# A change to a kernel

A Trainium2 kernel in raw Bass. Each change is traced through the code before it is run; then its result is given, and at the end why.

## The inputs

From the reference program:

~~~python
kernel_name = 'mk_gnn_preln_d4_gnn_r16_031f81'
~~~

The reference program's inputs, by name, type and shape:

~~~text
x: float32 [6250, 128]
src: int32 [100000]
dst: int32 [100000]
edge_attr_128: float32 [100000, 128]
L0_gnn_w1: float32 [128, 128]
L0_gnn_b1: float32 [128]
L0_gnn_w2: float32 [128, 128]
L0_gnn_b2: float32 [128]
L1_gnn_Wq: float32 [128, 128]
L1_gnn_bq: float32 [128]
L1_gnn_Wk: float32 [128, 128]
L1_gnn_bk: float32 [128]
L1_gnn_Wv: float32 [128, 128]
L1_gnn_bv: float32 [128]
L1_gnn_We: float32 [128, 128]
L1_gnn_Wskip: float32 [128, 128]
L1_gnn_bskip: float32 [128]
L1_gnn_Wbeta: float32 [384, 1]
L1_gnn_ln_gamma: float32 [128]
L1_gnn_ln_beta: float32 [128]
L2_gnn_W_neigh1: float32 [128, 128]
L2_gnn_b_neigh1: float32 [128]
L2_gnn_W_self1: float32 [128, 128]
L2_gnn_b_self1: float32 [128]
L2_gnn_W_neigh2: float32 [128, 128]
L2_gnn_b_neigh2: float32 [128]
L2_gnn_W_self2: float32 [128, 128]
L2_gnn_b_self2: float32 [128]
L3_gnn_W_src: float32 [128, 128]
L3_gnn_b_src: float32 [128]
L3_gnn_W_dst: float32 [128, 128]
L3_gnn_b_dst: float32 [128]
L3_gnn_W_edge: float32 [256, 128]
L3_gnn_b_edge: float32 [128]
L3_gnn_W_gate: float32 [384, 3]
L3_gnn_b_gate: float32 [3]
~~~

## The kernel

This version passes the check below. Parts that the changes do not touch are left out, as marked.

~~~python
import numpy as np
import concourse.bass as bass
from concourse import mybir
from contextlib import ExitStack, contextmanager
P = 128
NODES, EDGES, D = 6250, 100000, 128
HEADS = 8
HEAD_DIM = D // HEADS
BLOCKS = -(-NODES // P)
TAIL = NODES - (BLOCKS - 1) * P
TILES = -(-EDGES // P)
STEPS_MAX = TILES + BLOCKS - 1
# ... lines 13 to 18 left out
PAIRS = -(-TILES // 2)
# ... lines 20 to 25 left out
VBLOCKS = -(-(NODES + PAIRS + 1) // P)
VSTEPS = VBLOCKS + BLOCKS - 1
# ... lines 28 to 45 left out
GROUP = 7
GROUPS = BLOCKS // GROUP
# ... lines 48 to 64 left out
EPS = 1e-5
# ... lines 66 to 76 left out
BIASES = """L0_b2 L1_bq L1_bk L1_bv L1_bskip L1_gamma L1_beta L1_Wbeta_out L1_Wbeta_skip
# ... lines 78 to 96 left out
def pair_loop(engine, count, step):
    with engine.Fori(0, count // 2) as i:
        for s in range(2):
            step(i * 2 + s, s)
    for n in range(count // 2 * 2, count):
        step(n, n % 2)
class Chain:
    def __init__(self, engine, sem):
        self.engine, self.sem, self.count, self.turn = engine, sem, 0, None
    def after(self, instruction):
        instruction.then_inc(self.sem, 1)
        self.count += 1
        self.engine.wait_ge(self.sem, self.count if self.turn is None else self.turn + self.count)
# ... lines 110 to 118 left out
def program(nc, a, out):
    F32, I32, BF16 = mybir.dt.float32, mybir.dt.int32, mybir.dt.bfloat16
    ALU, ACT, AX = mybir.AluOpType, mybir.ActivationFunctionType, mybir.AxisListType
    PE, DVE, SP, ACTIVATION = (mybir.EngineType.PE, mybir.EngineType.DVE, mybir.EngineType.SP,
                               mybir.EngineType.Activation)
    ds = bass.ds
    with ExitStack() as ctx:
# ... lines 126 to 154 left out
        acc_flat = sb("acc", [P, BLOCKS * ATT_W])
        def by_block(flat, n=BLOCKS, width=D):
            return flat[:, 0:n * width].rearrange("p (b f) -> p b f", f=width)
        x, h, t, w, acc = (by_block(v) for v in (x_flat, h_flat, t_flat, w_flat, acc_flat))
        stat = sb("stat", [P, 8, BLOCKS])
        dinv, half_dinv, half_dinv2, inv_deg, root_deg = (
            sb(n, [P, BLOCKS]) for n in ("dinv", "half_dinv", "half_dinv2", "inv_deg", "root_deg"))
        logits_flat = sb("logits", [P, 2 * BLOCKS * 4])
# ... lines 163 to 189 left out
        w_logit = sb("w_logit", [P, 8])
# ... lines 191 to 222 left out
        halves = part(attr_t_flat, 0, (BLOCKS, 6))
# ... lines 224 to 243 left out
        before = sb("before", [P, CHUNKS], I32)
# ... lines 245 to 308 left out
        def sem(name):
            if name not in sems:
                sems[name] = ctx.enter_context(nc.semaphore(name))
            return sems[name]
# ... lines 313 to 322 left out
        def weight(name):
            return weights_once[:, WEIGHTS_ONCE.index(name), :] if name in WEIGHTS_ONCE else weights[:, WEIGHTS.index(name), :]
# ... lines 325 to 423 left out
        def pairs_dve(dve, chain):
# ... lines 425 to 452 left out
            nc.vector.tensor_tensor(v_begun, v_tops.unsqueeze(1).broadcast_to((P, PAIR_CHUNKS, VBLOCKS)),
                                    pair_small[:, 5, :].unsqueeze(2).broadcast_to((P, PAIR_CHUNKS, VBLOCKS)), ALU.is_ge).then_inc(sem("asked"), 1)
# ... lines 455 to 595 left out
        def v_steps_dve(dve, chain):
# ... lines 597 to 607 left out
            nc.vector.scalar_tensor_tensor(col(V_COUNT), col(V_LAST), 1.0, col(V_FIRST), ALU.add, ALU.subtract).then_inc(sem("asked"), 1)
            dve.wait_ge(sem("answered"), ANSWERED.index("v_summed") + 1)
            chain.after(nc.vector.tensor_tensor(col(V_START), banks(4)[:, 2 * BLOCKS:2 * BLOCKS + 1], col(V_COUNT), ALU.subtract))
            nc.vector.tensor_tensor(col(V_LEAD), col(V_FIRST), col(V_START), ALU.subtract).then_inc(sem("asked"), 1)
# ... lines 612 to 665 left out
        def split_act(act, j, source):
            def high(g):
                act.wait_ge(sem("source_ready"), j * GROUPS + g + 1)
                nc.scalar.activation(group(xs, g)[:, :, 0:D], group(source, g), ACT.Copy).then_inc(sem("high_ready"), 1)
            def middle(g):
                act.wait_ge(sem("left_ready"), j * GROUPS + g + 1)
                nc.scalar.activation(group(xs, g)[:, :, D:2 * D], group(left_over, g), ACT.Copy).then_inc(sem("middle_ready"), 1)
# ... lines 673 to 677 left out
        def split_dve(dve, j, source, make):
            def left(g):
                dve.wait_ge(sem("high_ready"), j * GROUPS + g + 1)
                nc.vector.tensor_tensor(group(left_over, g), group(source, g), group(xs, g)[:, :, 0:D], ALU.subtract).then_inc(sem("left_ready"), 1)
            def low(g):
                dve.wait_ge(sem("middle_ready"), j * GROUPS + g + 1)
                dve.wait_ge(sem("left_ready"), j * GROUPS + g + 1)
                nc.vector.tensor_tensor(group(xs, g)[:, :, 2 * D:SPLIT], group(left_over, g), group(xs, g)[:, :, D:2 * D],
                                        ALU.subtract).then_inc(sem("xs_ready"), 1)
# ... lines 687 to 693 left out
        def dense_pe(pe, j):
            def multiply(v, s, turn, first=False):
                wait(pe, sem("y_ready"), j * VBLOCKS + v - 1)
                at = banks(s)[:, 0:SPLIT]
                for hf in range(2):
                    pe.wait_ge(adj_in[2 * s + hf], 16 * (turn + j * (VBLOCKS // 2) + 1))
# ... lines 700 to 705 left out
            def combine(s, n, block):
                pe.wait_ge(sem("hot_v_ready"), j * VSTEPS + s + 1)
                if not isinstance(s, int) or s >= STEP_RING:
                    pe.wait_ge(sem("sum_added"), s + (j * VSTEPS - STEP_RING + 1))
                nc.tensor.matmul(combined(n), hot_v[:, n % STEP_RING, :], one(y, block), start=True, stop=True).then_inc(sem("summed"), 1)
            def combine_pair(v, first, n, blocks):
                pe.wait_ge(sem("y_ready"), v + j * VBLOCKS)
                for e in range(PAIR_STEPS):
                    combine(first + e, n + e, blocks[e])
            blocks = registers(PE, v_row, 0, PAIR_STEPS * (PEELED - LATER_V), VBLOCKS - 1)
# ... lines 716 to 719 left out
            with pe.Fori(PEELED // 2, VBLOCKS // 2) as i:
                blocks = registers(PE, v_row, i * 4 - 2 * LATER_V, 2 * PAIR_STEPS, VBLOCKS - 1)
                for s in range(2):
                    multiply(i * 2 + s, s, i)
# ... lines 724 to 738 stand in the diff
                dve.wait_ge(sem("y_high"), j * VBLOCKS + v + 1)
                dve.sem_inc(sem("turn"), 1)
                nc.vector.tensor_tensor(one(y, v), one(y, v), banks(s)[:, D:2 * D], ALU.add).then_inc(sem("y_middle"), 1)
                dve.wait_ge(sem("y_middle"), j * VBLOCKS + v + 1)
                dve.sem_inc(sem("turn"), 1)
                nc.vector.tensor_tensor(one(y, v), one(y, v), banks(s)[:, 2 * D:SPLIT], ALU.add).then_inc(sem("y_ready"), 1)
            def make_hots(first, n):
                for e in range(PAIR_STEPS):
                    nc.vector.tensor_tensor(hot_v[:, (n + e) % STEP_RING, :], iota[:], rel_v[:, ds(first + e, 1)].broadcast_to((P, P)),
                                            ALU.is_equal).then_inc(sem("hot_v_ready"), 1)
            def add_pair(first, n, blocks):
                for e in range(PAIR_STEPS):
                    dve.wait_ge(sem("summed"), j * VSTEPS + first + (e + 1))
                    wait(dve, sem("sum_added"), j * VSTEPS + first + e)
                    nc.vector.tensor_tensor(one(acc, blocks[e]), one(acc, blocks[e]), combined(n + e), ALU.add).then_inc(sem("sum_added"), 1)
            for v in range(LATER_V):
                take(v, v % 2)
            make_hots(0, 0)
            blocks = registers(DVE, b_row, 0, PAIR_STEPS, BLOCKS - 1)
            take(LATER_V, LATER_V % 2)
            make_hots(PAIR_STEPS, PAIR_STEPS)
            add_pair(0, 0, blocks)
            def turn(i, behind=lambda v: None):
                blocks = registers(DVE, b_row, i * 4 - 2 * LATER_V, 2 * PAIR_STEPS, BLOCKS - 1)
                for s in range(2):
                    take(i * 2 + s, s)
                    add_pair(i * 4 + (2 * s - 2 * LATER_V), 2 * s - 2 * LATER_V, blocks[2 * s:])
                    make_hots(i * 4 + (2 * s - 2 * LATER_V + PAIR_STEPS), 2 * s - 2 * LATER_V + PAIR_STEPS)
                    behind(i * 2 + s)
            def complete_at(v):
                dve.wait_ge(sem("sum_added"), j * VSTEPS + 2 * (v - LATER_V) + PAIR_STEPS)
                complete(v - EARLY_FROM)
            turns = (VBLOCKS if complete is None else EARLY_FROM) // 2
            with dve.Fori((LATER_V + 1) // 2, turns) as i:
                turn(i)
            for i in range(turns, VBLOCKS // 2):
                turn(i, complete_at)
            blocks = registers(DVE, b_row, VSTEPS - PAIR_STEPS, PAIR_STEPS, BLOCKS - 1)
            add_pair(VSTEPS - PAIR_STEPS, VSTEPS - PAIR_STEPS, blocks)
            dve.wait_ge(sem("sum_added"), (j + 1) * VSTEPS)
        def group(v, g):
            return v[:, ds(g * GROUP, GROUP), :]
        def group_nodes(v, g):
            return v[:, ds(g * GROUP, GROUP)].unsqueeze(2).broadcast_to((P, GROUP, D))
        LEFT_RING = 3
        left_ring = [part(work, (2 + k) * GROUP * D, (GROUP, D)) for k in range(LEFT_RING)]
        def split_products_act(act, j, products, ahead=lambda g: None):
            def high(g):
                nc.scalar.activation(group(xs, g)[:, :, 0:D], products.output(act, g, 0), ACT.Copy).then_inc(sem("high_ready"), 1)
            def middle(g):
                act.wait_ge(sem("left_ready"), j * GROUPS + g + 1)
                nc.scalar.activation(group(xs, g)[:, :, D:2 * D], left_ring[g % LEFT_RING], ACT.Copy).then_inc(sem("middle_ready"), 1)
# ... lines 791 to 802 left out
        def split_products_dve(dve, j, products):
            def left(g):
                dve.wait_ge(sem("high_ready"), j * GROUPS + g + 1)
                nc.vector.tensor_tensor(left_ring[g % LEFT_RING], products.output(dve, g, 0), group(xs, g)[:, :, 0:D],
                                        ALU.subtract).then_inc(sem("left_ready"), 1)
                dve.wait_ge(sem("left_ready"), j * GROUPS + g + 1)
                dve.sem_inc(sem("g_used"), 1)
            def low(g):
                dve.wait_ge(sem("middle_ready"), j * GROUPS + g + 1)
                nc.vector.tensor_tensor(group(xs, g)[:, :, 2 * D:SPLIT], left_ring[g % LEFT_RING], group(xs, g)[:, :, D:2 * D],
                                        ALU.subtract).then_inc(sem("xs_ready"), 1)
            for g in range(GROUPS):
                left(g)
                products.outputs[1][2](g, products.output(dve, g, 1)).then_inc(sem("g_used"), 1)
# ... lines 817 to 819 left out
        class Products:
# ... lines 821 to 830 left out
            def copy(self, act, g):
                act.wait_ge(sem("g_t"), self.src0 + g + 1)
                nc.scalar.activation(self.turned(g), banks(0, 2)[:, 0:GROUP * P].rearrange("p (b f) -> p b f", f=P),
                                     self.function).then_inc(sem("g_t_copied"), 1)
            def act(self, act, ahead=lambda g: None):
                ahead(0)
                ahead(1)
                for g in range(GROUPS):
                    self.copy(act, g)
                    if g + 2 < GROUPS:
                        ahead(g + 2)
            def pe(self, pe, sums=0):
                def turn(g):
                    pe.wait_ge(sem(self.event), g + 1)
                    wait(pe, sem("g_t_copied"), self.src0 + g)
                    for j in range(GROUP):
                        last = nc.tensor.transpose(banks(0, 2)[:, j * P:(j + 1) * P], self.source[:, g * GROUP + j, :], ident[:])
                    last.then_inc(sem("g_t"), 1)
                def multiply(g):
                    pe.wait_ge(sem("g_t_copied"), self.src0 + (g + 1 if self.event is not None else 0))
                    for o, (matrix, columns, _) in enumerate(self.outputs):
                        wait(pe, sem("g_used"), self.out0 + max(self.number(g, o) - OUT_SETS + 1, 0))
                        pe.sem_inc(sem("turn"), 1)
                        for j in range(GROUP):
                            last = nc.tensor.matmul(self.place(g, o)[:, j, 0:columns], self.turned(g)[:, j, :], matrix, start=True, stop=True)
                        last.then_inc(sem("g_out"), 1)
                if self.event is None:
                    for g in range(GROUPS):
                        multiply(g)
                    return
                turn(0)
                for g in range(GROUPS):
                    if g + 1 < GROUPS:
                        turn(g + 1)
                    if g == 0:
                        wait(pe, sem("sum_added"), sums)
                    multiply(g)
# ... lines 868 to 873 left out
                    take(g, self.output(dve, g, o)).then_inc(sem("g_used"), 1)
# ... lines 875 to 879 left out
        def with_bias(target, name):
            return lambda g, src: nc.vector.tensor_tensor(group(target, g), src, bias(name, GROUP), ALU.add)
        def onto(target):
            return lambda g, src: nc.vector.tensor_tensor(group(target, g), group(target, g), src, ALU.add)
        def onto_scaled(target, source, by, g):
            for j in range(GROUP):
                b = g * GROUP + j
# ... lines 887 to 893 stand in the diff
            wide = b_logit[:].unsqueeze(1).broadcast_to((P, GROUP, 8))
            nc.vector.tensor_tensor(group(logits_src, g), src[:, :, 0:4], wide[:, :, 0:4], ALU.add)
            return nc.vector.tensor_tensor(group(logits_dst, g), src[:, :, 4:8], wide[:, :, 4:8], ALU.add)
        def take_skip(g, src):
            return nc.vector.tensor_scalar(stat[:, 6, ds(g * GROUP, GROUP)], src[:, :, 0], b_skip_beta[:], None, ALU.add)
        p_l0 = Products("l0_ready", acc, [(weight("L0_w1"), D, take_l0)], ACT.Relu)
        p_qkv = Products("qkv_ready", h, [(weight("L1_Wk"), D, with_bias(acc, "L1_bk")), (weight("L1_Wv"), D, with_bias(w, "L1_bv"))],
                         turned=lambda g: group(t, g))
        p_q = Products(None, h, [(weight("L1_Wskip"), D, with_bias(h, "L1_bskip")), (w_skip_beta[:], 1, take_skip),
# ... lines 903 to 923 stand in the diff
                b = g * GROUP + j
# ... lines 925 to 941 stand in the diff
                    b = g * GROUP + j
                    last = nc.scalar.activation(target[:, ds(b, 1), :].rearrange("p b f -> p (b f)"),
                                                source[:, ds(b, 1), :].rearrange("p b f -> p (b f)"), function,
# ... lines 945 to 952 stand in the diff
        ATT_TURN0 = TURN0[ATT_PASS]
        RING2 = 2
        def part_weights(k, i, r):
# ... lines 956 to 961 left out
        UNROLLED = STRETCH_PARTS[0] // PARTS
        STORE_BACK, LOAD_BACK, WEIGHT_BACK, WEIGH_BACK, HOT_BACK, SUM_BACK, ADD_BACK = 3, 29, 30, 31, 31, 32, 33
# ... lines 964 to 984 left out
        def part_of(k, i, r, back):
            at = FIRST_PART[k] + r - back
            n = i * PARTS + at
            if isinstance(n, int):
                of = stretch_of(max(n, 0))
            else:
                of = k if back < UNROLLED * PARTS else k - 1
# ... lines 992 to 1026 left out
        def att_sp(sp, k):
            def step(i, r):
# ... lines 1029 to 1034 left out
                m, of, turn, rm = part_of(k, i, r, LOAD_BACK)
# ... lines 1036 to 1079 left out
        def weighed(engine, of, turn, r):
            engine.wait_ge(sem("exp_ready"), FIRST_PIECE[of + 1])
            engine.wait_ge(value_in[r], 32 * (turn + FIRST_PART[of] // PARTS + 1))
# ... lines 1083 to 1088 left out
        def att_pool(pool):
            pool.wait_ge(sem("table_out"), KV_TABLE)
            pool.wait_ge(sem("g_out"), p_qkv.out0 + p_qkv.number(GROUPS, 0))
# ... lines 1092 to 1100 left out
        def weights_act(act, m, of, turn, r):
            wait(act, sem("win_done"), (m - PARTS + 1) * U)
            act.sem_inc(sem("turn"), 1)
            act.wait_ge(sem("exp_ready"), FIRST_PIECE[of + 1])
            nc.scalar.activation(msg_att[:, r * U:(r + 1) * U, D:ATT_W], part_weights(of, turn, r), ACT.Copy).then_inc(sem("msg_weights"), 1)
        def hot_act(act, m, r):
# ... lines 1107 to 1109 left out
            nc.scalar.activation(hot_sum[:, r * U:(r + 1) * U, :], banks(1), ACT.Relu, bias=1.0, scale=-1.0).then_inc(sem("hot_by_act"), 1)
# ... lines 1111 to 1115 left out
        def att_act(act, k):
            def copy(n, r):
# ... lines 1118 to 1121 left out
                nc.scalar.activation(hot_t[:, r % RING2], banks(1), ACT.Relu, bias=1.0, scale=-1.0).then_inc(sem("att_copied"), 1)
            def step(i, r):
# ... lines 1124 to 1131 left out
                m, of, turn, rm = part_of(k, i, r, WEIGHT_BACK)
# ... lines 1133 to 1156 left out
        def job_act(act, k, name, g):
            piece = slice(g * U * P, (g + 1) * U * P)
            target, source = {
# ... lines 1160 to 1170 left out
            nc.scalar.activation(target, source, ACT.Copy).then_inc(sem("job_copied"), 1)
# ... lines 1172 to 1176 left out
        def tail_act(act):
            act.wait_ge(sem("exp_ready"), FIRST_PIECE[STRETCHES])
            for m in range(TAIL_PART, ALL_PARTS):
# ... lines 1180 to 1184 left out
                nc.scalar.activation(tail_hot(m).rearrange("p u n -> p (u n)"), banks(6 + m % TAIL_HOTS), ACT.Relu, bias=1.0, scale=-1.0).then_inc(sem("hot_by_act"), 1)
        def att_pe(pe, k):
# ... lines 1187 to 1230 left out
            def step(i, r):
                p = i * PARTS + r if k and isinstance(i, int) else None
                n, of, local, _ = part_of(k, i, r, 0)
# ... lines 1234 to 1243 left out
                m, of, local, rm = part_of(k, i, r, HOT_BACK)
# ... lines 1245 to 1285 left out
        def att_dve(dve, chain, k):
# ... lines 1287 to 1320 left out
            def step(i, r, pair=0, half=0):
                n, of, turn, rn = part_of(k, i, r, 2)
# ... lines 1323 to 1325 left out
                m, of, turn, rm = part_of(k, i, r, WEIGH_BACK)
# ... lines 1327 to 1456 left out
        def take_max(dve, chain, k):
            for g in range(RUN_PARTS[k]):
                dve.wait_ge(sem("job_copied"), job_number(k, "back", g) + 1)
                piece = slice(g * U * P, (g + 1) * U * P)
                nc.vector.tensor_tensor(scores[k % 2][:, piece], scores[k % 2][:, piece], resets_all[:, piece], ALU.subtract).then_inc(sem("turn_used"), 1)
# ... lines 1462 to 1470 left out
        def beta_act(act):
            act.wait_ge(sem("beta_dve"), 1)
            nc.scalar.activation(stat[:, 1, :], stat[:, 0, :], ACT.Exp, scale=-1.0).then_inc(sem("beta_exp"), 1)
        def att_end_dve(dve, chain):
            sums = by_block(acc_flat, BLOCKS, ATT_W)
            rz = part(edge_flat, 0, (BLOCKS, HEADS))
            def by_head(v, g):
                return group(v, g)[:, :, 0:D].rearrange("p b (h d) -> p b h d", h=HEADS)
            def normalise(g):
                nc.vector.tensor_tensor(by_head(w, g), by_head(sums, g), group(rz, g).unsqueeze(3).broadcast_to((P, GROUP, HEADS, HEAD_DIM)),
                                        ALU.mult).then_inc(sem("att_out"), 1)
            def weigh_out(g):
                dve.wait_ge(sem("att_out"), g + 1)
                nc.vector.tensor_tensor(group(h, g), group(w, g), bias("L1_Wbeta_out", GROUP), ALU.mult).then_inc(sem("out_weighed"), 1)
            def sum_out(g):
                dve.wait_ge(sem("out_weighed"), g + 1)
                nc.vector.tensor_reduce(stat[:, 0, ds(g * GROUP, GROUP)], group(h, g), AX.X, ALU.add).then_inc(sem("beta_out"), 1)
            chain.after(nc.vector.tensor_scalar(rz, sums[:, :, D:ATT_W], 0.5, None, ALU.max))
            chain.after(nc.vector.reciprocal(rz, rz))
# ... lines 1490 to 1497 left out
            nc.vector.tensor_tensor(stat[:, 0, :], stat[:, 0, :], stat[:, 6, :], ALU.add).then_inc(sem("beta_dve"), 1)
            dve.wait_ge(sem("h_moved"), 32)
            for g in range(GROUPS):
                nc.vector.tensor_tensor(group(t, g), group(t, g), group(w, g), ALU.subtract).then_inc(sem("mix_out"), 1)
            dve.wait_ge(sem("beta_exp"), 1)
            chain.after(nc.vector.tensor_scalar(stat[:, 1, :], stat[:, 1, :], 1.0, None, ALU.add))
            chain.after(nc.vector.reciprocal(stat[:, 2, :], stat[:, 1, :]))
            dve.sem_inc(sem("beta_dve"), 1)
            with chain.loop(GROUPS, 1) as g:
                dve.wait_ge(sem("mix_scaled"), g + 1)
# ... lines 1508 to 1514 stand in the diff
            def shift_rows(g):
                dve.wait_ge(sem("att_weighted"), g + 1)
                nc.vector.tensor_tensor(group(w, g), group(w, g), bias("L1_beta", GROUP), ALU.add).then_inc(sem("att_affine"), 1)
            def onto_x(g):
                dve.wait_ge(sem("att_affine"), g + 1)
                nc.vector.scalar_tensor_tensor(group(x, g), group(w, g), 0.0, group(x, g), ALU.max, ALU.add).then_inc(sem("x_mixed"), 1)
# ... lines 1521 to 1531 left out
        def scale_nodes(act, g, target, factor, event):
            for j in range(GROUP):
                b = g * GROUP + j
                at = target[:, ds(b, 1), :].rearrange("p b f -> p (b f)")
                last = nc.scalar.activation(at, at, ACT.Copy, scale=factor(b))
            last.then_inc(sem(event), 1)
        def mix_act(act):
            act.wait_ge(sem("beta_dve"), 2)
            with act.Fori(0, GROUPS) as g:
                act.wait_ge(sem("mix_out"), g + 1)
                act.sem_inc(sem("turn"), 1)
                scale_nodes(act, g, t, lambda b: stat[:, 2, ds(b, 1)], "mix_scaled")
# ... lines 1544 to 1548 left out
        def gate_pool(pool):
            for g in (GROUPS - 2, GROUPS - 1):
                pool.wait_ge(*gate_stored(g))
            pool.wait_ge(sem("g_out"), p_gate.out0 + p_gate.number(GROUPS, 0))
# ... lines 1553 to 1559 left out
        def gate_act(act):
# ... lines 1561 to 1563 left out
            def copy(i, r):
# ... lines 1565 to 1567 left out
                nc.scalar.activation(hot_t[:, r % RING2], banks(0), ACT.Relu, bias=1.0, scale=-1.0).then_inc(sem("gate_copied"), 1)
                if not isinstance(i, int) or i:
                    act.wait_ge(sem("win_done"), gate_sums.done0 + U * ((i - 1) * PARTS + r + 1))
                nc.scalar.activation(hot[:, r * U:(r + 1) * U, :], banks(1), ACT.Relu, bias=1.0, scale=-1.0).then_inc(sem("gate_copied"), 1)
# ... lines 1572 to 1606 left out
        def gate_dve(dve, chain):
            def logits(i, r):
# ... lines 1609 to 1616 left out
                nc.vector.tensor_tensor(z, z, gate_max[r % RING2].unsqueeze(2).broadcast_to((P, U, 4)),
                                        ALU.subtract).then_inc(sem("gate_in"), 1)
            def gates(i, r):
# ... lines 1620 to 1623 left out
                nc.vector.reciprocal(gate_max[r % RING2], gate_sum[r % RING2]).then_inc(sem("gate_step"), 1)
# ... lines 1625 to 1643 left out
            with dve.Fori(0, GROUPS) as g:
                nc.vector.tensor_tensor(group(sums, g), group(sums, g), group(sums2, g), ALU.add).then_inc(sem("gates_summed"), 1)
            with chain.loop(GROUPS, 1) as g:
# ... lines 1647 to 1652 left out
                nc.vector.tensor_tensor(group(x, g), at, group(w, g), ALU.add).then_inc(sem("out_ready"), 1)
# ... lines 1654 to 1659 left out
        def gate_end_pool(pool):
            sums = by_block(acc_flat, BLOCKS, GATE_W)
            with pool.Fori(0, GROUPS) as g:
# ... lines 1663 to 1668 left out
                pool.tensor_tensor(group(w, g), group(w, g), group(x, g), ALU.add).then_inc(sem("gate2_part"), 1)
# ... lines 1670 to 1685 left out
        def derived_dve(dve, chain):
# ... lines 1687 to 1690 left out
            def add(into, other, op=ALU.add):
                target = biases[:, BIASES.index(into), :]
# ... lines 1693 to 1711 left out
        def _(sp):
# ... lines 1713 to 1757 left out
            for g in range(GROUPS):
                sp.wait_ge(sem("g_used"), p_qkv.out0 + p_qkv.number(g, 1) + 1)
                for k, source in enumerate((acc, w)):
                    sp.dma_start(blocks_of(node_rows(tab_kv)[:, :, k * D:(k + 1) * D], g), blocks_of(source, g)).then_inc(sem("table_out"), 16)
            sp.wait_ge(sem("window_in"), 16 * 2)
            att_sp_begin(sp)
            sp.wait_ge(sem("g_used"), p_q.out0 + p_q.number(GROUPS, 0))
# ... lines 1765 to 1770 left out
            with nc.allow_non_contiguous_dma(reason="four logits of each node"):
                for g in range(GROUPS):
                    sp.wait_ge(sem("g_used"), p_gate.out0 + p_gate.number(g, 2) + 1)
                    for columns, source in ((slice(0, D), acc), (slice(D, KV), h), (slice(KV, GATE_ROW), logits_src)):
                        sp.dma_start(blocks_of(node_rows(tab_gate)[:, :, columns], g), blocks_of(source, g)).then_inc(gate_stored(g)[0], 16)
# ... lines 1776 to 1821 left out
            gate_pool(pool)
            gate_end_pool(pool)
        @block.scalar
# ... lines 1825 to 1831 stand in the diff
            dense_act(act, 0)
# ... lines 1833 to 1857 stand in the diff
        def _(pe):
            pe.wait_ge(sem("tiles_compared"), 1)
            for c in range(TILE_CHUNKS):
# ... lines 1861 to 1876 left out
                    last = nc.tensor.transpose(ps[:, at:at + P], edge_f[k][:, c, :], ident[:])
            last.then_inc(sem("rows_t"), 1)
            derived_pe(pe)
# ... lines 1880 to 1886 stand in the diff
            for k in range(STRETCHES):
                att_pe(pe, k)
            tail_pe(pe)
            p_sage1.pe(pe)
# ... lines 1891 to 1897 stand in the diff
        @block.vector
        def _(dve):
            chain = Chain(dve, sem("dve_chain"))
# ... lines 1901 to 1922 left out
            chain.after(nc.vector.tensor_tensor(tile_ends[:, 0, :], blk[:, 1, :], blk[:, 0, :], ALU.subtract))
            chain.after(nc.vector.tensor_scalar(setup[:, 1, :], tile_ends[:, 0, :], 1.0, None, ALU.add))
            chain.after(nc.vector.tensor_tensor_scan(setup[:, 2, :], setup[:, 1, :], setup[:, 3, :], 0.0, ALU.add, ALU.add))
            chain.after(nc.vector.tensor_tensor(setup[:, 2, :], setup[:, 2, :], setup[:, 1, :], ALU.subtract))
            chain.after(nc.vector.tensor_tensor(setup[:, 4, :], setup[:, 0, :], setup[:, 2, :], ALU.subtract))
            chain.after(nc.vector.tensor_copy(setup[:, 5, 0:1], setup[:, 4, 0:1]))
            chain.after(nc.vector.tensor_tensor(setup[:, 5, 1:TILES], setup[:, 4, 1:TILES], setup[:, 4, 0:TILES - 1], ALU.subtract))
# ... lines 1930 to 1938 left out
            chain.after(nc.vector.tensor_scalar(step_i[:, 2, :], step_f[:, 0, :], float(P), -float(P), ALU.mult, ALU.add))
            dve.sem_inc(sem("step_tables"), 1)
            same_dve(dve, chain, FIRST_BATCHES, BATCHES)
# ... lines 1942 to 1948 stand in the diff
                chain.after(nc.vector.tensor_tensor(next_rows[:, of_group, :], next_rows_i[:, of_group, :],
                                                    node_no[:, of_group].unsqueeze(2).broadcast_to((P, GROUP, P)), ALU.is_le))
                chain.after(nc.vector.tensor_reduce(up_to[:, of_group], next_rows[:, of_group, :], AX.X, ALU.add))
            chain.after(nc.vector.scalar_tensor_tensor(up_to, full_tiles, float(P), up_to, ALU.mult, ALU.add))
            nc.vector.tensor_scalar(up_to, up_to, float(EDGES), None, ALU.min).then_inc(sem("up_to"), 1)
            deg = stat[:, 0, :]
            dve.wait_ge(sem("up_to_before"), 1)
            chain.after(nc.vector.tensor_tensor(deg, up_to, banks(7)[:, 0:BLOCKS], ALU.subtract))
            chain.after(nc.vector.tensor_scalar(inv_deg[:], deg, 1.0, None, ALU.max))
            chain.after(nc.vector.reciprocal(inv_deg[:], inv_deg[:]))
            nc.vector.tensor_scalar(stat[:, 3, :], deg, 1.0, None, ALU.add).then_inc(sem("var_ready"), 1)
            chain.after(nc.vector.tensor_scalar(root_deg[:], deg, 1.0, None, ALU.add))
            rsqrt_dve(dve, chain, 1, dinv[:])
# ... lines 1962 to 1971 left out
            chain.after(nc.vector.tensor_tensor(edge_f[REL], edge_f[LAST], base, ALU.subtract))
# ... lines 1973 to 1995 left out
            chain.after(nc.vector.tensor_scalar(half_dinv[:], dinv[:], 0.5, None, ALU.mult))
            chain.after(nc.vector.tensor_tensor(half_dinv2[:], half_dinv[:], dinv[:], ALU.mult))
# ... lines 1998 to 2008 left out
            def scaled_rows(g):
                dve.wait_ge(sem("h0_ready"), g + 1)
                nc.vector.tensor_tensor(group(acc, g), group(t, g), group_nodes(dinv[:], g), ALU.mult).then_inc(sem("source_ready"), 1)
            split_dve(dve, 0, acc, scaled_rows)
            chain.after(nc.vector.tensor_tensor(t, t, by_node(root_deg[:]), ALU.mult))
            chain.after(nc.vector.tensor_tensor(acc, acc, t, ALU.add))
            dense_dve(dve, 0)
            def second_rows(g):
# ... lines 2017 to 2029 stand in the diff
                    if k < GROUPS:
                        nc.vector.tensor_tensor(group(x, k), group(x, k), group(h, k), ALU.add).then_inc(sem("x_added"), 1)
# ... lines 2032 to 2034 left out
            dve.sem_inc(sem("win_added"), TURN)
            for k in range(STRETCHES):
# ... lines 2037 to 2043 stand in the diff
            chain.after(nc.vector.tensor_tensor(x, x, bias("L2_bn2"), ALU.add))
            def first_layer(g):
                onto_scaled(t, lambda j: acc[:, g * GROUP + j, :], inv_deg, g).then_inc(sem("h3_ready"), 1)
            dense_dve(dve, 2, first_layer)
            first_layer(EARLY_GROUPS)
            split_products_dve(dve, 3, p_sage2)
            chain.after(nc.vector.memset(acc_flat[:, 0:BLOCKS * D], 0.0))
            def second_layer(g):
# ... lines 2052 to 2060 stand in the diff
                dve.wait_ge(*gate_stored(g))
                dve.sem_inc(sem("turn"), 1)
                for flat in (acc_flat, h_flat):
                    nc.vector.tensor_copy(flat[:, ds(g * GROUP * D, GROUP * D)], zero_col.broadcast_to((P, GROUP * D))).then_inc(sem("gate_zeroed"), 1)
            for g in range(GROUPS):
                p_gate.outputs_dve(dve, g)
                if g:
                    zero(g - 1)
            zero(GROUPS - 1)
            p_gate_dst.dve(dve)
            gate_dve(dve, chain)
def kernel(**inputs):
# ... lines 2073 to 2075 left out
    src, dst, attr = v["src"], v["dst"], v["edge_attr_128"]
    pad = TILES * P - EDGES
    dst_tiles = np.concatenate([dst, np.full(pad + P, NO_NODE, dst.dtype)]).reshape(TILES + 1, P)
    src_tiles = np.concatenate([src, np.zeros(pad, src.dtype)]).reshape(TILES, P)
# ... lines 2080 to 2082 left out
    stacked = {"L0_w1": v["L0_w1"], "L0_w2t": v["L0_w2"].T, "L1_Wq": v["L1_Wq"], "L1_Wk": v["L1_Wk"], "L1_Wv": v["L1_Wv"],
               "L1_We": v["L1_We"], "L1_Wskip": v["L1_Wskip"], "L2_Wn1t": v["L2_W_neigh1"].T, "L2_Ws1t": v["L2_W_self1"].T,
               "L2_Wn2t": v["L2_W_neigh2"].T, "L2_Ws2t": v["L2_W_self2"].T, "L3_Wsrc": v["L3_W_src"], "L3_Wdst": v["L3_W_dst"],
# ... lines 2086 to 2091 left out
    arrays = {
# ... lines 2093 to 2104 left out
        "bias_cols": np.stack([v["L0_b1"], v["L3_b_src"], v["L3_b_dst"], v["L3_b_edge"]], axis=1),
# ... lines 2106 to 2115 left out
~~~

## The check

Each version is built for the chip and then run in the instruction-level simulator with its race detector on. The run must end, and the outputs must be finite and agree with the reference within bounds. A version can fail by a data race, a semaphore race, a deadlock, NaN or inf, wrong values, a read of memory that it has not written, or a refusal by the build. The simulator fills memory that was never written with NaN and refuses most reads of bytes that still belong to an earlier tile.

## Change 1, to the kernel above

~~~diff
--- before.py
+++ after.py
@@ -724,15 +724,23 @@
                     combine_pair(i * 2 + s, i * 4 + (2 * s - 2 * LATER_V), 2 * s - 2 * LATER_V, blocks[2 * s:])
             blocks = registers(PE, v_row, VSTEPS - PAIR_STEPS, PAIR_STEPS, VBLOCKS - 1)
             combine_pair(VBLOCKS, VSTEPS - PAIR_STEPS, VSTEPS - PAIR_STEPS, blocks)
-        def dense_act(act, j):
+        def dense_act(act, j, behind_sums=None):
             def high(v, s):
                 act.wait_ge(sem("adj_used"), j * HALVES + v * 2 + 2)
                 act.sem_inc(sem("turn"), 1)
                 nc.scalar.activation(one(y, v), banks(s)[:, 0:D], ACT.Copy).then_inc(sem("y_high"), 1)
-            pair_loop(act, VBLOCKS, high)
+            if behind_sums is None:
+                pair_loop(act, VBLOCKS, high)
+                return
+            pair_loop(act, NORM_AT + 1 - (NORM_AT + 1) % 2, high)
+            for v in range(NORM_AT + 1 - (NORM_AT + 1) % 2, VBLOCKS):
+                high(v, v % 2)
+                if v == NORM_AT + 1:
+                    behind_sums()
         BLOCK_BEHIND = LATER_V + (BEHIND + 1) // 2
         EARLY_GROUPS = GROUPS - 1
         EARLY_FROM = VBLOCKS - EARLY_GROUPS
+        NORM_AT = EARLY_FROM + GROUPS // 2
         assert EARLY_FROM % 2 == 0 and (EARLY_GROUPS * GROUP - 1) + BLOCK_BEHIND <= EARLY_FROM
         def dense_dve(dve, j, complete=None):
             def take(v, s):
@@ -887,7 +895,7 @@
                 last = nc.vector.scalar_tensor_tensor(target[:, b, :], source(j), by[:, b:b + 1], target[:, b, :], ALU.mult, ALU.add)
             return last
         def take_l0(g, src):
-            return onto_scaled(x, lambda j: src[:, j, :], half_dinv, g)
+            return nc.vector.tensor_tensor(group(x, g), group(x, g), src, ALU.add)
         def take_queries(g, src):
             return nc.vector.scalar_tensor_tensor(group(t, g), src, 1.0 / HEAD_DIM ** 0.5, bias("L1_bq", GROUP), ALU.mult, ALU.add)
         def take_logits(g, src):
@@ -903,21 +911,23 @@
                                  (weight("L1_Wq"), D, take_queries)], turned=lambda g: group(t, g))
         p_sage1 = Products("h2_ready", acc, [(weight("L2_Wn1t"), D, None), (weight("L2_Ws1t"), D, with_bias(t, "L2_bn1"))])
         p_sage2 = Products("h3_ready", t, [(weight("L2_Wn2t"), D, None), (weight("L2_Ws2t"), D, onto(x))], ACT.Relu)
-        p_gate = Products("gate_ready", h, [(weight("L3_Wsrc"), D, with_bias(acc, "L3_b_src")), (w_logit[:], 8, take_logits),
+        p_gate = Products("gate_ready", acc, [(weight("L3_Wsrc"), D, with_bias(acc, "L3_b_src")), (w_logit[:], 8, take_logits),
                                             (weight("L3_Wedge_src"), D, lambda g, src: nc.vector.tensor_copy(group(h, g), src))],
                           turned=lambda g: group(t, g))
         p_gate_dst = Products(None, h, [(weight("L3_Wedge_dst"), D, with_bias(w, "L3_b_edge")), (weight("L3_Wdst"), D, with_bias(t, "L3_b_dst"))],
                               turned=lambda g: group(t, g))
-        def root_act(act, m):
+        NORM_GROUPS = GROUPS // 2 + 1
+        NORM_FIRST, NORM_LATER = slice(0, NORM_GROUPS * GROUP), slice(NORM_GROUPS * GROUP, BLOCKS)
+        def root_act(act, m, of=slice(0, BLOCKS)):
             act.wait_ge(sem("var_ready"), m + 1)
-            nc.scalar.activation(stat[:, 4, :], stat[:, 3, :], ACT.Sqrt).then_inc(sem("root_ready"), 1)
-        def rsqrt_dve(dve, chain, m, result):
+            nc.scalar.activation(stat[:, 4, of], stat[:, 3, of], ACT.Sqrt).then_inc(sem("root_ready"), 1)
+        def rsqrt_dve(dve, chain, m, result, of=slice(0, BLOCKS)):
             dve.wait_ge(sem("root_ready"), m + 1)
-            chain.after(nc.vector.reciprocal(stat[:, 5, :], stat[:, 4, :]))
-            chain.after(nc.vector.tensor_tensor(stat[:, 6, :], stat[:, 5, :], stat[:, 5, :], ALU.mult))
-            chain.after(nc.vector.tensor_tensor(stat[:, 6, :], stat[:, 6, :], stat[:, 3, :], ALU.mult))
-            chain.after(nc.vector.tensor_scalar(stat[:, 6, :], stat[:, 6, :], -0.5, 1.5, ALU.mult, ALU.add))
-            chain.after(nc.vector.tensor_tensor(result, stat[:, 5, :], stat[:, 6, :], ALU.mult))
+            chain.after(nc.vector.reciprocal(stat[:, 5, of], stat[:, 4, of]))
+            chain.after(nc.vector.tensor_tensor(stat[:, 6, of], stat[:, 5, of], stat[:, 5, of], ALU.mult))
+            chain.after(nc.vector.tensor_tensor(stat[:, 6, of], stat[:, 6, of], stat[:, 3, of], ALU.mult))
+            chain.after(nc.vector.tensor_scalar(stat[:, 6, of], stat[:, 6, of], -0.5, 1.5, ALU.mult, ALU.add))
+            chain.after(nc.vector.tensor_tensor(result, stat[:, 5, of], stat[:, 6, of], ALU.mult))
         late_halves = part(logits_flat, 0, (BLOCKS, 6))
         def norm_stats(source, g, halves=halves):
             for j in range(GROUP):
@@ -925,17 +935,21 @@
                 last = nc.vector.bn_stats(halves[:, ds(b, 1), :].rearrange("p b k -> p (b k)"),
                                           source[:, ds(b, 1), :].rearrange("p b f -> p (b f)"))
             last.then_inc(sem("stats_done"), 1)
-        def norm_end(dve, chain, norm, m, halves=halves):
-            dve.wait_ge(sem("stats_done"), GROUPS * (norm + 1))
-            mean_even, sq_even, mean_odd, sq_odd = (halves[:, :, k] for k in (1, 2, 4, 5))
-            chain.after(nc.vector.tensor_tensor(stat[:, 0, :], mean_even, mean_odd, ALU.subtract))
-            chain.after(nc.vector.tensor_tensor(stat[:, 2, :], sq_even, sq_odd, ALU.add))
-            chain.after(nc.vector.tensor_tensor(stat[:, 0, :], stat[:, 0, :], stat[:, 0, :], ALU.mult))
-            chain.after(nc.vector.tensor_scalar(stat[:, 2, :], stat[:, 2, :], 1.0 / D, EPS, ALU.mult, ALU.add))
-            nc.vector.scalar_tensor_tensor(stat[:, 3, :], stat[:, 0, :], 0.25, stat[:, 2, :], ALU.mult, ALU.add).then_inc(sem("var_ready"), 1)
-            chain.after(nc.vector.tensor_tensor(stat[:, 1, :], mean_even, mean_odd, ALU.add))
-            rsqrt_dve(dve, chain, m, stat[:, 7, :])
-            nc.vector.scalar_tensor_tensor(stat[:, 2, :], stat[:, 1, :], -0.5, stat[:, 7, :], ALU.mult, ALU.mult).then_inc(sem("norm_ready"), 1)
+        def norm_vars(dve, chain, stats, halves=halves, of=slice(0, BLOCKS)):
+            dve.wait_ge(sem("stats_done"), stats)
+            mean_even, sq_even, mean_odd, sq_odd = (halves[:, of, k] for k in (1, 2, 4, 5))
+            chain.after(nc.vector.tensor_tensor(stat[:, 0, of], mean_even, mean_odd, ALU.subtract))
+            chain.after(nc.vector.tensor_tensor(stat[:, 2, of], sq_even, sq_odd, ALU.add))
+            chain.after(nc.vector.tensor_tensor(stat[:, 0, of], stat[:, 0, of], stat[:, 0, of], ALU.mult))
+            chain.after(nc.vector.tensor_scalar(stat[:, 2, of], stat[:, 2, of], 1.0 / D, EPS, ALU.mult, ALU.add))
+            nc.vector.scalar_tensor_tensor(stat[:, 3, of], stat[:, 0, of], 0.25, stat[:, 2, of], ALU.mult, ALU.add).then_inc(sem("var_ready"), 1)
+            chain.after(nc.vector.tensor_tensor(stat[:, 1, of], mean_even, mean_odd, ALU.add))
+        def norm_scales(dve, chain, m, of=slice(0, BLOCKS)):
+            rsqrt_dve(dve, chain, m, stat[:, 7, of], of)
+            nc.vector.scalar_tensor_tensor(stat[:, 2, of], stat[:, 1, of], -0.5, stat[:, 7, of], ALU.mult, ALU.mult).then_inc(sem("norm_ready"), 1)
+        def norm_end(dve, chain, stats, m, halves=halves, of=slice(0, BLOCKS)):
+            norm_vars(dve, chain, stats, halves, of)
+            norm_scales(dve, chain, m, of)
         def norm_rows(norm, source, function, event):
             def rows_of(act, g, target):
                 for j in range(GROUP):
@@ -945,8 +959,8 @@
                                                 bias=stat[:, 2, ds(b, 1)], scale=stat[:, 7, ds(b, 1)])
                 last.then_inc(sem(event), 1)
             return rows_of
-        def norm_act(act, norm, source, target, function, event):
-            act.wait_ge(sem("norm_ready"), norm + 1)
+        def norm_act(act, norm, ready, source, target, function, event):
+            act.wait_ge(sem("norm_ready"), ready)
             with act.Fori(0, GROUPS) as g:
                 norm_rows(norm, source, function, event)(act, g, target)
         TAIL_PART = ALL_PARTS - SUM_LAG
@@ -1508,7 +1522,7 @@
                 dve.sem_inc(sem("turn"), 1)
                 chain.after(nc.vector.tensor_tensor(group(w, g), group(w, g), group(t, g), ALU.add))
                 norm_stats(w, g)
-            norm_end(dve, chain, 2, 3)
+            norm_end(dve, chain, 3 * GROUPS, 4)
             def scale_rows(g):
                 dve.wait_ge(sem("att_normed"), g + 1)
                 nc.vector.tensor_tensor(group(w, g), group(w, g), bias("L1_gamma", GROUP), ALU.mult).then_inc(sem("att_weighted"), 1)
@@ -1825,7 +1839,7 @@
         def _(act):
             counts_act(act)
             root_act(act, 0)
-            norm_act(act, 0, x, t, ACT.Relu, "h0_ready")
+            norm_act(act, 0, 1, x, t, ACT.Relu, "h0_ready")
             root_act(act, 1)
             node_ends_act(act)
             split_act(act, 0, acc)
@@ -1833,25 +1847,34 @@
             split_act(act, 1, acc)
             dense_act(act, 1)
             p_l0.act(act)
-            root_act(act, 2)
+            root_act(act, 2, NORM_FIRST)
             act.wait_ge(sem("norm_ready"), 2)
-            p_qkv.act(act, lambda g: norm_rows(1, x, ACT.Relu, "qkv_ready")(act, g, h))
+            def qkv_rows(g):
+                if g == NORM_GROUPS:
+                    root_act(act, 3, NORM_LATER)
+                    act.wait_ge(sem("norm_ready"), 3)
+                norm_rows(1, x, ACT.Relu, "qkv_ready")(act, g, h)
+            p_qkv.act(act, qkv_rows)
             for k in range(STRETCHES):
                 att_act(act, k)
             tail_act(act)
             beta_act(act)
             mix_act(act)
-            root_act(act, 3)
-            norm_act(act, 2, w, w, ACT.Identity, "att_normed")
             root_act(act, 4)
-            act.wait_ge(sem("norm_ready"), 4)
+            norm_act(act, 2, 4, w, w, ACT.Identity, "att_normed")
+            root_act(act, 5)
+            act.wait_ge(sem("norm_ready"), 5)
             split_products_act(act, 2, p_sage1, lambda g: norm_rows(3, x, ACT.Relu, "h2_ready")(act, g, acc))
             dense_act(act, 2)
             split_products_act(act, 3, p_sage2)
-            dense_act(act, 3)
-            root_act(act, 5)
-            act.wait_ge(sem("norm_ready"), 5)
-            p_gate.act(act, lambda g: norm_rows(4, x, ACT.Relu, "gate_ready")(act, g, h))
+            dense_act(act, 3, lambda: root_act(act, 6, NORM_FIRST))
+            act.wait_ge(sem("norm_ready"), 6)
+            def gate_norm_rows(g):
+                if g == NORM_GROUPS:
+                    root_act(act, 7, NORM_LATER)
+                    act.wait_ge(sem("norm_ready"), 7)
+                norm_rows(4, x, ACT.Relu, "gate_ready")(act, g, acc)
+            p_gate.act(act, gate_norm_rows)
             gate_act(act)
             gate_end_act(act)
         @block.tensor
@@ -1880,7 +1903,7 @@
             pe.wait_ge(sem("cols_ready"), 1)
             dense_pe(pe, 0)
             dense_pe(pe, 1)
-            p_l0.pe(pe)
+            p_l0.pe(pe, 2 * VSTEPS)
             p_qkv.pe(pe)
             p_q.pe(pe)
             pe.wait_ge(sem("g_used"), p_q.out0 + p_q.number(GROUPS, 0))
@@ -1891,7 +1914,7 @@
             dense_pe(pe, 2)
             p_sage2.pe(pe, 3 * VSTEPS)
             dense_pe(pe, 3)
-            p_gate.pe(pe)
+            p_gate.pe(pe, 4 * VSTEPS)
             p_gate_dst.pe(pe)
             pe.wait_ge(sem("g_used"), p_gate_dst.out0 + p_gate_dst.number(GROUPS, 0))
             gate_pe(pe)
@@ -1942,7 +1965,7 @@
             dve.wait_ge(sem("x_in"), 32)
             with dve.Fori(0, GROUPS) as g:
                 norm_stats(x, g)
-            norm_end(dve, chain, 0, 0)
+            norm_end(dve, chain, GROUPS, 0)
             for g in range(GROUPS):
                 of_group = slice(g * GROUP, (g + 1) * GROUP)
                 dve.wait_ge(sem("next_in"), 16 * BLOCKS)
@@ -2017,13 +2040,17 @@
                 nc.vector.tensor_tensor(group(acc, g), group(acc, g), group_nodes(half_dinv2[:], g), ALU.mult).then_inc(sem("source_ready"), 1)
             split_dve(dve, 1, acc, second_rows)
             chain.after(nc.vector.tensor_tensor(acc, acc, t, ALU.add))
-            dense_dve(dve, 1)
-            dve.sem_inc(sem("l0_ready"), GROUPS)
+            def halved(g):
+                nc.vector.tensor_tensor(group(acc, g), group(acc, g), group_nodes(half_dinv[:], g), ALU.mult).then_inc(sem("l0_ready"), 1)
+            dense_dve(dve, 1, halved)
+            halved(EARLY_GROUPS)
             def l0_stats(g):
                 dve.wait_ge(sem("g_used"), p_l0.out0 + g + 1)
                 norm_stats(x, g)
+                if g == NORM_GROUPS - 1:
+                    norm_end(dve, chain, GROUPS + NORM_GROUPS, 2, of=NORM_FIRST)
             p_l0.dve(dve, behind=l0_stats)
-            norm_end(dve, chain, 1, 2)
+            norm_end(dve, chain, 2 * GROUPS, 3, of=NORM_LATER)
             p_qkv.dve(dve)
             def residual(g):
                 for k in ((0, 1) if g == 0 else (g + 1,)):
@@ -2037,7 +2064,7 @@
                 att_dve(dve, chain, k)
             tail_dve(dve, chain)
             att_end_dve(dve, chain)
-            norm_end(dve, chain, 3, 4)
+            norm_end(dve, chain, 4 * GROUPS, 5)
             dve.sem_inc(sem("dense_open"), 2)
             split_products_dve(dve, 2, p_sage1)
             chain.after(nc.vector.memset(acc_flat[:, 0:BLOCKS * D], 0.0))
@@ -2052,9 +2079,13 @@
                 onto_scaled(x, lambda j: acc[:, g * GROUP + j, :], inv_deg, g).then_inc(sem("mean_added"), 1)
                 dve.wait_ge(sem("mean_added"), g + 1)
                 norm_stats(x, g, late_halves)
+                if EARLY_FROM + g == NORM_AT:
+                    norm_vars(dve, chain, 4 * GROUPS + NORM_GROUPS, late_halves, NORM_FIRST)
+                if EARLY_FROM + g == NORM_AT + 1:
+                    norm_scales(dve, chain, 6, NORM_FIRST)
             dense_dve(dve, 3, second_layer)
             second_layer(EARLY_GROUPS)
-            norm_end(dve, chain, 4, 5, late_halves)
+            norm_end(dve, chain, 5 * GROUPS, 7, late_halves, NORM_LATER)
             zero_col = small[:, 0, 10 * U:10 * U + 1]
             chain.after(nc.vector.memset(zero_col, 0.0))
             def zero(g):
~~~

### Trace

1. The diff, hunk by hunk.
 - `dense_act` gains `behind_sums`; `NORM_AT` is new.
 - `take_l0` becomes a plain add of PSUM `src` onto `x`.
 - `p_gate` source moves from `h` to `acc`; `NORM_FIRST` and `NORM_LATER` are new.
 - `root_act` and `rsqrt_dve` take a column slice of `stat`.
 - `norm_end` is split into `norm_vars` and `norm_scales`, with an explicit stats count; `norm_act` takes `ready`.
 - The attention norm becomes m=4, residual 5, gate 6 and 7, l0 2 and 3.
 - ACT: `qkv_rows`, `gate_norm_rows`, and a root inside the fourth dense pass.
 - PE: `p_l0.pe(pe, 2 * VSTEPS)` and `p_gate.pe(pe, 4 * VSTEPS)`.
 - DVE: `halved` as the completion of dense pass 1; norms inside `l0_stats` and `second_layer`.

2. Constants. BLOCKS = 49, GROUPS = 7, TILES = 782, PAIRS = 391. VBLOCKS = ceil(6642/128) = 52 and VSTEPS = 100. EARLY_GROUPS = 6, EARLY_FROM = 46, NORM_AT = 49, NORM_GROUPS = 4. NORM_FIRST is 0:28 and NORM_LATER 28:49.

3. Do the counts agree? `stats_done` ends its phases at 7, 14, 21, 28, 35. The waits are 7; 11 and 14; 21; 28; 32 and 35, each matching the groups already given to `norm_stats`. `var_ready`: m=0 first norm, m=1 degree, m=2,3 l0, 4 attention, 5 residual, 6,7 gate. ACT calls roots 0 to 7 in that order, each waiting m+1, and DVE waits `root_ready` m+1. `norm_ready` gets 1 to 7; ACT waits 1, 2, 3, 4, 5, 6, 7. All consistent.

4. Does l0's mid-phase norm hang? DVE stops in `l0_stats(3)` at `root_ready` 3, and ACT issues root 2 only after all seven `p_l0` copies. Copy 6 needs PE `turn(6)`, which follows `multiply(4)`. That waits for `g_used` at out0 + 5 - OUT_SETS. `l0_stats(3)` itself has waited for out0 + 4, so even OUT_SETS = 1 suffices. Closed.

5. Does the later half of qkv hang? DVE waits `root_ready` 4 before any qkv output is used. ACT order is ahead 0, 1, copy 0, ahead 2, copy 1, ahead 3, copy 2, ahead 4, where root 3 sits. Copy 2 needs `turn(2)`, which follows `multiply(0)` only. Its outputs 0 and 1 ask for max(number - OUT_SETS + 1, 0), zero for two or more sets, and every l0 use is past. No cycle.

6. The same for the gate has three outputs, so `multiply(0)` asks for number 2. With OUT_SETS = 3 that is 0; with 2 it would be 1 and would hang. The constant is left out. The transposes take `banks(0, 2)`, and an output of 7*128 fp32 is 3584 bytes, two banks; the six remaining banks hold three sets. The Trainium skill's "PSUM — Partial Sum Buffer" gives eight banks of 2 KiB per partition. Nothing printed contradicts three, so no hang is shown.

7. Does the root inside dense pass 3 deadlock? ACT runs v = 0..49 in the pair loop, then `high(50)`, root 6, `high(51)`. DVE at v=49 calls `second_layer(3)` with `norm_vars`, needing nothing of v=50; that sets `var_ready` 7. DVE `take(50)` needs only `high(50)`. Then `second_layer(4)` runs `norm_scales`, waiting for `root_ready` 7, which ACT gives before `high(51)`. `take(51)` follows. Closed by that order.

8. Are `stat` rows raced? While ACT reads rows 2 and 7, columns 0:28, DVE writes columns 28:49 only. Root m writes row 4 over its own slice. Row 1 is chained before `norm_scales` reads it. Row 2 is overwritten by the last instruction, whose inputs are rows 1 and 7, both chained. The calls between `norm_vars` and `norm_scales` touch `x` and `late_halves`, not `stat`. Disjoint bytes, so no race.

9. Does ACT writing `acc` early collide? Group 0 is written once `norm_ready` is 6, after `second_layer(4)`. DVE may then still run `take(51)`, the last adds, and `second_layer(5)` and `(6)`, which read blocks 35 to 48. The assert `(EARLY_GROUPS * GROUP - 1) + BLOCK_BEHIND <= EARLY_FROM` puts blocks up to 41 as final by v=46, so late adds touch later blocks. ACT writes only groups 0..3 before `norm_ready` 7, and their earlier reads were closed by `mean_added`. `x` groups 0..3 are likewise settled, while DVE writes groups 5 and 6.

10. `p_gate` writing `acc` from source `acc`: DVE writes group g after `g_out` of g, and PE transposed group g before that multiply. `zero(g - 1)` comes later still, after `gate_stored`. Closed.

11. Can transposes overwrite PSUM that DVE still reads? Before leaving the dense pass, PE runs `combine_pair(VBLOCKS, ...)`, waiting for `y_ready` at 52 + j*52; every `take` has finished with banks 0 and 1. The output sets wait for `sum_added` at 200 for pass 1 and 400 for pass 3, equal to `(j + 1) * VSTEPS`. These are the added arguments.

12. Is `halved` correct? It runs after the `sum_added` wait in `complete_at`, for g = 0..5 at v = 46..51, and g=6 after the final wait. `l0_ready` reaches 7, one per group. Before, `x` gained half_dinv times (relu(acc) W). `dinv` is positive, so relu(c*z) = c*relu(z) and the row factor passes through the matmul: the same value. `take_l0` has one PSUM input, legal on VectorE.

13. Does the earlier `qkv_rows` write to `h` hit live data? It may run while PE multiplies l0 groups 4 to 6. PE is past dense pass 1, and DVE touches `x`, `halves` and `stat`. The default `turned` buffer is left out; `left_ring` starting at slot 2 of `work` suggests its ring is `work` slots 0 and 1. Whether `work` shares bytes with `h` is not printed, nor is any other user of `norm_ready`. The qkv turned copies to `t` wait for `g_t`, behind all l0 matmuls.

14. Weighing. Counts, slices and circular waits close. The riskiest new access is ACT writing `acc` groups 0..3 under the tail of the fourth dense pass, closed by `mean_added` and the assert. Left over are the unseen OUT_SETS and the aliasing of `h`. A pass is forecast, with a race or a hang as the alternatives.

Verdict before the run: it passes the check (chance of passing: 77 in 100).

### Result

The version passed the check. It also gave the right result on a Trainium2 chip.

## Why change 1 passed

A near version failed with a data race:

~~~text
RaceCondition: Single-core race (core 0)
READ(logits) without proper synchronization with prior op WRITE(logits) which is DVE instruction #5359, but this READ is only synchronized with DVE instructions through #5356.
Prior Instruction I-59003 : DVE TensorTensor out=[dt.float32@logits_set+196:[[392, 128], [1, 28]]] in=[dt.float32@ps_set+2052:[[4096, 128], [128, 7], [1, 4]], dt.float32@b_logit_set+4:[[8, 128], [0, 7], [1, 4]]] op=AluOpType.add  update:S[g_used]++1
[cut]
~~~

From that version to this one:

~~~diff
--- before.py
+++ after.py
@@ -2086,4 +2086,5 @@
             dense_dve(dve, 3, second_layer)
             second_layer(EARLY_GROUPS)
+            norm_end(dve, chain, 5 * GROUPS, 7, late_halves, NORM_LATER)
             zero_col = small[:, 0, 10 * U:10 * U + 1]
             chain.after(nc.vector.memset(zero_col, 0.0))
@@ -2095,6 +2096,4 @@
             for g in range(GROUPS):
                 p_gate.outputs_dve(dve, g)
-                if g == 0:
-                    norm_end(dve, chain, 5 * GROUPS, 7, late_halves, NORM_LATER)
                 if g:
                     zero(g - 1)
~~~

The easiest place to break is `late_halves = part(logits_flat, 0, (BLOCKS, 6))`: the gate norm's statistics share `logits_flat` with the logits that `take_logits` writes. The statistics fill elements 0 to 293, and those of `NORM_LATER` (blocks 28 to 48) fill 168 to 293.

The line that keeps it right is `norm_end(dve, chain, 5 * GROUPS, 7, late_halves, NORM_LATER)` straight after `second_layer(EARLY_GROUPS)`. The last read of `late_halves` sits inside `chain.after`, which waits for it, so every read has finished before the first `p_gate.outputs_dve(dve, g)`.

The near version made that call after the outputs of group 0. Its message names the write I-59003, a TensorTensor add to `logits_set+196` of 28 elements. Read as elements, that is 196 to 223, inside the later statistics (blocks 32 to 37). It fits the `logits_dst` add of group 0. The READ is not named; likely it is the first subtract of `norm_vars`, synchronised only through #5356 while the write is #5359.

The rule comes from the code's layout and the message. The Trainium skill's "VectorE: DVE Perf Modes" adds that a same-engine read-after-write needs more than the DRAIN. A wait alone would still leave overwritten statistics; that variant was not run.

The trace in hindsight. The forecast was right. Steps 3, 7, 9 and 11 carried it: the statistics counts 32 and 35, root 6 between `high(50)` and `high(51)`, the `acc` groups 0 to 3, and the waits for 200 and 400 sums close as written. One detail is false and harmless: step 13 lets the early `qkv_rows` run beside l0 groups 4 to 6, but those rows come after copy 6, which by step 4 follows `multiply(4)`, so only groups 5 and 6 can still be multiplying. The gap is that step 8 names `late_halves` only as something the calls touch instead of `stat`, and no step sees that it lies in `logits_flat`, which `take_logits` overwrites, although that line is printed. Step 6 rested on a guess of three output sets and step 13 on unprinted aliasing of `h`. The pass settles that neither hangs nor races in the simulator, and the chip run gave the right result.

To carry over. When a norm or other reduction is split or moved later past a stage's outputs, check which buffer its statistics borrow, and that the last read of them completes before that stage's first write to the same bytes.
